# A change to a kernel

A Trainium2 kernel in raw Bass. Each change is traced through the code before it is run; then its result is given, and at the end why.

## The inputs

From the reference program:

~~~python
kernel_name = 'mk_gnn_ffn_d1_gnn_r8_933d51'
~~~

The reference program's inputs, by name, type and shape:

~~~text
x: float32 [1250, 512]
src: int32 [20000]
dst: int32 [20000]
L0_gnn_W_self: float32 [512, 512]
L0_gnn_W_neigh: float32 [512, 512]
L0_gnn_b: float32 [512]
L0_ffn_w_gate: float32 [1408, 512]
L0_ffn_w_up: float32 [1408, 512]
L0_ffn_w_down: float32 [512, 1408]
~~~

## The kernel

This version passes the check below. Parts that the changes do not touch are left out, as marked.

~~~python
from contextlib import ExitStack
import concourse.bass as bass
from concourse import mybir
F32 = mybir.dt.float32
F32R = mybir.dt.float32r
BF16 = mybir.dt.bfloat16
U16 = mybir.dt.uint16
I32 = mybir.dt.int32
ALU = mybir.AluOpType
ACT = mybir.ActivationFunctionType
P = 128
WIN = 50
ROUND = 12582912.0
LN_EPS = 1e-5
NORM_EPS = 1e-12
Q_EPS = 1e-5
SLOPE = 0.01
def gnn_ffn(nc, x, src, dst, w_self, w_neigh, bias, w_gate, w_up, w_down, out):
    N, D = x.shape
    E = src.shape[0]
    F = w_gate.shape[0]
    TP = 125
    NT = N // TP
    KD = D // P
    NF = F // P
    NC = -(-E // P)
    NCP = 160
    EPD = E // N
    SC = 5
    NB = 1 + NC // SC
    LASTB = N - WIN
    WINS = [(0, 14), (4, 22), (11, 31), (18, 40), (24, 50)]
    WINS_0 = [(0, 14), (4, 30)]
    WINS_N = [(8, 31), (17, 38), (26, 45), (35, 50), (45, 50)]
    HOTW = NT * max(b - a for a, b in WINS)
    assert (N, D, E, F) == (TP * NT, 512, EPD * N, 1408) and NC == 157 == 2 + SC * (NB - 1) and NT * WIN <= 512
    HOT = 7
    RW = 4 * P
    RAWS = 4
    DEG = [(0, 3), (3, 6), (6, NT)]
    DEG_SLOT = [36, 57]
    DEG_BLOCKS = [11, 20]
    CHECK, FLAG = 20, 27
    DEG_COL = 500
    TQ = 126
    CT = [(0, 3), (3, 6), (6, NT)]
    CW = 512
# ... lines 48 to 58 left out
    def place(name, shape, dt, region, offset=0):
        return nc.alloc_sbuf_tensor_at(name, shape, dt, offset=at[region] + offset)
    def small(name, shape, dt):
        width = {F32: 4, F32R: 4, I32: 4, BF16: 2, U16: 2}[dt]
        for n in shape[1:]:
            width *= n
        o = used["small"]
        used["small"] = o + -(-width // 32) * 32
        assert used["small"] <= 13184, 0
        return place(name, shape, dt, "small", o)
    x_sb = place("x_sb", [TP, NT, D], F32, "x")
    tq_gu = place("tq_gu", [P, 2 * NF, D], BF16, "tq_gu")
    tq_d = place("tq_d", [P, KD, F], BF16, "tq_d")
# ... lines 72 to 77 left out
    SB, SBS = 8, 3
    hot_src = place("hot_src", [P, SBS, SB, P], BF16, "tq_d")
    MAGS = 2
# ... lines 81 to 84 left out
    offs = [SBS * SB * P * 2] + [9472 + sum(-(-2 * n // 32) * 32 for n in wide[1:j]) for j in range(1, SC)]
    iota_w = [place(f"iota_w{j}", [P, wide[j]], U16, "tq_d", offs[j]) for j in range(SC)]
    assert offs[0] + 2 * wide[0] <= 6656 and offs[-1] + 2 * wide[-1] <= KD * F * 2
    row19, row20, row21 = (i * D * 2 for i in (19, 20, 21))
    win_lo = place("win_lo", [P, NCP], F32, "tq_gu", row19)
    win_hi = place("win_hi", [P, NCP], F32, "tq_gu", row20)
    rel = place("rel", [P, NCP], F32, "tq_gu", row21)
    base_f = place("base_f", [P, NB], F32, "tq_gu", row19 + 640)
    base_i = place("base_i", [P, NB], I32, "tq_gu", row19 + 768)
    gap_w = place("gap_w", [P, NB - 1], F32, "tq_gu", row20 + 640)
    least = place("least", [P, NB - 1], F32, "tq_gu", row20 + 768)
    gap = place("gap", [P, NB - 1], F32, "tq_gu", row21 + 640)
    gap_ok = place("gap_ok", [P, NB - 1], F32, "tq_gu", row21 + 768)
    inside = place("inside", [P, 2], F32, "tq_gu", row21 + 896)
    y_hi = place("y_hi", [TP, NT, D], F32R, "y")
    y_lo = place("y_lo", [TP, NT, D], F32R, "y", NT * D * 4)
    a_t = place("a_t", [TP, NT, N], F32R, "a")
# ... lines 102 to 121 left out
    ones_r = small("ones_r", [P, 2], F32R)
    eps = small("eps", [P, 1], F32)
    iota = small("iota", [P, 512], U16)
# ... lines 125 to 127 left out
    src_lo = small("src_lo", [P, NCP], F32)
    key = small("key", [P, NCP], F32)
    tmp = small("tmp", [P, NCP], F32)
    flag = small("flag", [P, 1], I32)
    bias_b = small("bias_b", [P, D], F32)
    absum = small("absum", [P, 132], F32)
    nscale = small("nscale", [P, 132], F32)
    thr = small("thr", [P, 132], F32)
    bn = small("bn", [P, NT, 6], F32)
    mv = small("mv", [P, NT, 2], F32)
    sd = small("sd", [P, NT], F32)
    rs = small("rs", [P, NT], F32)
# ... lines 140 to 151 left out
    xn = place("xn", [TQ, 2, D], F32, "xn")
    with ExitStack() as ctx:
        bank = [ctx.enter_context(nc.psum_tensor(f"bank{i}", [P, 512], F32)) for i in range(8)]
        def bf(i):
            return bank[i][:, :].bitcast(BF16)
        def sem(name):
            return ctx.enter_context(nc.semaphore(name))
        const_done = sem("const_done")
        edges_in = sem("edges_in")
        LN_GROUPS = [(0, 1), (1, 2), (2, 4), (4, NT)]
# ... lines 162 to 164 left out
        bias_in = sem("bias_in")
# ... lines 166 to 173 left out
        normed = sem("normed")
        xn_T = sem("xn_T")
        xnT_done = sem("xnT_done")
        y_ready = sem("y_ready")
        z_ready = sem("z_ready")
        yhi_done = sem("yhi_done")
        ylo_done = sem("ylo_done")
        z_out = sem("z_out")
        src_wide = sem("src_wide")
        hot_made = sem("hot_made")
        hot_used = sem("hot_used")
        zeroed = sem("zeroed")
# ... lines 186 to 193 left out
        ternary = sem("ternary")
        SLOTS = 8 * NT
        FIRST = 6
        def chunks_in(slot):
            def upto(s):
                return 0 if s < FIRST else min(NC, -(-NC * (s - FIRST + 1) // (SLOTS - FIRST)))
            return range(upto(slot - 1), upto(slot))
        first_chunk = [0] + [2 + SC * (k - 1) for k in range(1, NB)]
        last_chunk = [c - 1 for c in first_chunk[1:]] + [NC - 1]
        def window(c):
            k = max(k for k in range(NB) if first_chunk[k] <= c)
            return k, *(WINS_0 if k == 0 else WINS_N if k == NB - 1 else WINS)[c - first_chunk[k]]
        def chunk_used(c):
            k = window(c)[0]
            return (block_done, k + 1) if c == last_chunk[k] else (hot_used, c + 1 - k)
        def blocks_ending(slot):
            return [k for k in range(NB) if last_chunk[k] in chunks_in(slot)]
# ... lines 211 to 222 left out
        JOBS = len(job_load)
        load_end = [sum(n for _, n in loads[:l + 1]) for l in range(len(loads))]
        assert JOBS == 3 * NF * KD
        def tq_of(j):
            if j < 2 * NF * KD:
                return tq_gu[:, j // KD, (j % KD) * P:(j % KD + 1) * P]
            o, f = down_order[j - 2 * NF * KD]
            return tq_d[:, o, f * P:(f + 1) * P]
        def raw_of(j):
            l, i = job_load[j]
            return raw[:, l % RAWS, i * P:(i + 1) * P]
        def mag_of(j):
            l, i = job_load[j]
            return (mag_early if l < LOADS1 else mag_late)[:, l % MAGS, i * P:(i + 1) * P]
        LOADS1 = 2 * NF + 3
        JOBS1 = load_end[LOADS1 - 1]
        def jobs_in(slot, lag):
            def upto(s):
                return max(0, min(JOBS1, -(-JOBS1 * (s - lag + 1) // (SLOTS - 16))))
            return range(upto(slot - 1), upto(slot))
        GB, GC = 50, 32
        GK, GQ = N // GB, NCP // GC
# ... lines 245 to 265 left out
        def x1_bank(t):
            return bank[t % 2 if t < 7 else 7]
        xhi_done = sem("xhi_done")
        xlo_done = sem("xlo_done")
        NL = len(loads) - LOADS1
        def down_jobs(n):
            lo, hi = (LOADS1 + max(0, min(NL, 3 * i // 2)) for i in (n, n + 1))
            return range(load_end[lo - 1], load_end[hi - 1])
        UNITS = [(0, 0), (0, 1), (1, 0), (1, 1), (0, 2), (1, 2)]
        UNITS += [(f, c) for f in range(2, NF - 3) for c in range(3)] + [(f, c) for c in (2, 0, 1) for f in range(NF - 3, NF)]
        NU = len(UNITS)
# ... lines 277 to 280 left out
        LAG = 3
        TURN = ["G0", "U0", "D1", "G1", "U1", "D2", "G2", "U2", "D3", "G3", "U3", "D0"]
        def by_act(u, what):
            if what == "O":
                return u in (6, 8, 0, 1)
            return what in ("G0", "U0") or what in ("D1", "D3")[:2 if u < NU - 1 else 0]
        def width(u):
            a, b = CT[UNITS[u][1]]
            return (b - a) * TQ
        def before(u):
            f, c = UNITS[u]
            return unit.get((f - 1, c))
        turn_of = {}
        pieces = []
        FINAL = [unit[NF - 1, c] for c in (2, 0, 1)]
# ... lines 296 to 307 left out
        RING = [2, 6, 1, 0, 4, 3, 5]
# ... lines 309 to 347 left out
        def sg_of(u):
            return (sg[:, u % 2, :] if u < NU - 1 else bank[7])[:, 0:width(u)]
        def hh_of(u):
            return (hh[:, u % 2, :] if u < NU - 1 else bank[7])[:, 0:width(u)]
        def took_sem(u, what):
            return act_took if by_act(u, what) else dve_took
        def bank_of(u, what):
            return bank[RING[index[u, what] % len(RING)]]
        def nodes_of(u):
            a, b = CT[UNITS[u][1]]
            return slice(a * TQ, b * TQ)
        def job_of(u, what):
            f, k = UNITS[u][0], int(what[1])
            return {"G": KD * f + k, "U": KD * (NF + f) + k, "D": 2 * KD * NF + down_order.index((k, f))}[what[0]]
        def general_dve(dve, any_outside):
            with dve.If(any_outside):
                dve.wait_ge(block_out, NB - 1)
                dve.wait_ge(block_done, NB)
                dve.sem_inc(gen_out, 1)
                with dve.Fori(0, GK) as k:
                    with dve.Fori(0, GQ) as q:
                        cs = bass.ds(q * GC, GC)
                        dve.drain()
                        nc.vector.tensor_scalar(tmp[:, 0:GC], dst_f[:, cs], blk0[:, bass.ds(k, 1)], None, ALU.subtract)
                        dve.drain()
                        nc.vector.tensor_scalar(win0[:, 0:GC], tmp[:, 0:GC], 0.0, None, ALU.is_ge)
                        dve.drain()
                        nc.vector.scalar_tensor_tensor(out=win0[:, 0:GC], in0=tmp[:, 0:GC], scalar=float(GB - 1),
                                                       in1=win0[:, 0:GC], op0=ALU.is_le, op1=ALU.mult)
                        nc.vector.scalar_tensor_tensor(out=key[:, 0:GC], in0=src_hi[:, cs], scalar=float(GB),
                                                       in1=tmp[:, 0:GC], op0=ALU.mult, op1=ALU.add)
                        dve.drain()
                        nc.vector.scalar_tensor_tensor(out=tmp[:, 0:GC], in0=key[:, 0:GC], scalar=1.0, in1=win0[:, 0:GC],
                                                       op0=ALU.add, op1=ALU.mult)
                        dve.drain()
                        nc.vector.tensor_scalar(key[:, 0:GC], tmp[:, 0:GC], 1.0, None, ALU.subtract)
                        dve.drain()
                        nc.vector.tensor_copy(tmp[:, 0:GC], src_lo[:, cs])
                        dve.drain()
                        done = (k * GQ + q) * GC
                        for j in range(GC):
                            dve.wait_ge(gen_used, 1 + done + j)
                            nc.vector.tensor_scalar(src_gen[:, 0:TP], iota[:, 0:TP], tmp[:, j:j + 1], None, ALU.is_equal)
                            nc.vector.tensor_scalar(hot_gen[:, 0:NT * GB], iota[:, 0:NT * GB], key[:, j:j + 1], None,
                                                    ALU.is_equal).then_inc(gen_hot, 1)
                    dve.wait_ge(gen_used, 1 + (k + 1) * (GQ * GC))
                    for s in range(NT):
                        last = nc.vector.tensor_scalar(a_t[:, s, bass.ds(k * GB, GB)], bank[7][0:TP, s * GB:(s + 1) * GB],
                                                       1.0, None, ALU.mult)
                    last.then_inc(gen_out, 1)
                for c, (a, b) in enumerate(DEG[:2]):
                    dve.wait_ge(gen_sum, c + 1)
                    nc.vector.tensor_copy(deg_row[:, 0:(b - a) * TP], bank[7][0:2, 0:(b - a) * TP]).then_inc(gen_taken, 1)
                dve.wait_ge(gen_sum, 3)
        def degree_row(c):
            a, b = DEG[c]
            n = (b - a) * TP + (b - a) % 2
            for s in range(NT):
                last = nc.tensor.matmul(bank[7][0:2, 0:n], ones_r[0:TP, :], a_t[:, s, a * TP:a * TP + n],
                                        start=s == 0, stop=s == NT - 1)
            return last
        def degree_columns(c):
            a, b = DEG[c]
            for t in range(a, b):
                last = nc.tensor.matmul(bank[7][0:TP, DEG_COL + t:DEG_COL + t + 1], deg_row[0:1, (t - a) * TP:(t - a + 1) * TP],
                                        ones[0:1, 0:1], start=True, stop=True, skip_group_check=True)
            return last
# ... lines 415 to 437 left out
        def _(sp):
            def load_x(g):
                a, b = LN_GROUPS[g]
                rows = x[a * TP:b * TP, :].rearrange("(t p) d -> p t d", p=TP)
                sp.dma_start(x_sb[0:112, a:b, :], rows[0:112]).then_inc(x_in[g], 16)
                sp.dma_start(x_sb[112:TP, a:b, :], rows[112:TP]).then_inc(x_in[g], 16)
# ... lines 444 to 446 left out
            for i, v in enumerate((src, dst)):
                sp.dma_start(e_i[:, 2 * i, :], v[0:P * P].rearrange("(c e) -> c e", e=P)).then_inc(edges_in, 16)
                n = E // P - P
                sp.dma_start(e_i[0:n, 2 * i + 1, :], v[P * P:(P + n) * P].rearrange("(c e) -> c e", e=P)).then_inc(edges_in, 16)
                sp.dma_start(e_i[n:n + 1, 2 * i + 1, 0:E - (P + n) * P],
                             v[(P + n) * P:E].rearrange("(c e) -> c e", c=1)).then_inc(edges_in, 16)
            load_x(1)
            sp.dma_start(w_sb[:, :, D:2 * D], w_self.rearrange("(k p) n -> p k n", p=P)).then_inc(w_self_in, 16)
            load_x(2)
            load_x(3)
            sp.dma_start(bias_b[:, :], bias.rearrange("(a n) -> a n", a=1).to_broadcast([P, D])).then_inc(bias_in, 16)
            for l, (w, n) in enumerate(loads):
                if l >= RAWS:
                    sp.wait_ge(ternary, load_end[l - RAWS])
                sp.dma_start(raw[:, l % RAWS, 0:n * P], w).then_inc(raw_in[l % RAWS], 16)
            for t, what in pieces:
                if what == "O":
# ... lines 464 to 472 left out
        def _(pool):
# ... lines 474 to 483 left out
            nc.gpsimd.iota(blk0[:], pattern=[[GB, GK]], base=0, channel_multiplier=0,
                           allow_small_or_imprecise_dtypes=True).then_inc(const_done, 1)
            nc.gpsimd.memset(ones[:], 1.0).then_inc(const_done, 1)
            nc.gpsimd.memset(eps[:], LN_EPS).then_inc(const_done, 1)
            nc.gpsimd.memset(xn[:], 0.0).then_inc(const_done, 1)
            for j, (lo, hi) in enumerate(WINS):
                nc.gpsimd.iota(iota_w[j][:], pattern=[[WIN, NT], [1, hi - lo]], base=lo, channel_multiplier=0,
                               allow_small_or_imprecise_dtypes=True).then_inc(rows_set, 1)
            nc.gpsimd.memset(a_t[:, :, LASTB:N].bitcast(F32), 0.0).then_inc(zeroed, 1)
            nc.gpsimd.memset(base_f[:, 0:1], 0.0).then_inc(zeroed, 1)
            nc.gpsimd.memset(base_f[:, NB - 1:NB], float(LASTB)).then_inc(zeroed, 1)
            for k, wins in ((0, WINS_0), (NB - 1, WINS_N)):
                for j, (lo, hi) in enumerate(wins):
                    c = first_chunk[k] + j
                    nc.gpsimd.memset(win_lo[:, c:c + 1], float(lo)).then_inc(rows_set, 1)
                    nc.gpsimd.memset(win_hi[:, c:c + 1], float(hi - 1)).then_inc(rows_set, 1)
            for j, (lo, hi) in enumerate(WINS):
                cs = slice(first_chunk[1] + j, first_chunk[NB - 1], SC)
# ... lines 502 to 509 left out
            def scales_of(l):
                js = slice(load_end[l] - loads[l][1], load_end[l])
                pool.wait_ge(abs_done, load_end[l])
                nc.gpsimd.tensor_scalar(thr[:, js], absum[:, js], 0.5 / P, 0.5 * Q_EPS, ALU.mult, ALU.add).then_inc(scales, 1)
# ... lines 514 to 518 left out
            def add_down(u, what):
                p = (u, what)
                o, slot = stage[p]
                pool.wait_ge(act_took, took[p])
                if (before(u), what) in added:
                    pool.wait_ge(d_added, added[before(u), what])
                to = acc[:, int(what[1]), nodes_of(u)]
                nc.gpsimd.tensor_tensor(to, to, d_one[:, o, slot, 0:width(u)], ALU.add).then_inc(d_added, 1)
# ... lines 527 to 554 left out
        def _(act):
            def layernorm_root(g, ready, var, sdev, done):
                a, b = g
                act.wait_ge(ready, b)
                nc.scalar.activation(sdev[0:TP, a:b], var[0:TP, a:b, 1], ACT.Sqrt, bias=eps[0:TP, :]).then_inc(done, 1)
            def spread_src(b):
                if b >= SBS:
                    act.wait_ge(*chunk_used(SB * (b - SBS + 1) - 1))
                n = min(SB, NC - SB * b)
                nc.scalar.activation(hot_src[:, b % SBS, 0:n, 0:TP],
                                     src_lo[:, SB * b:SB * b + n, None].to_broadcast([P, n, TP]), ACT.Copy).then_inc(src_wide, 1)
            def batches_in(slot):
                cs = chunks_in(slot + 3)
                return [c // SB for c in cs if c % SB == 0]
            def abs_of(j):
                l, i = job_load[j]
                act.wait_ge(raw_in[l % RAWS], 16 * (l // RAWS + 1))
                if i == 0 and l >= MAGS:
                    act.wait_ge(ternary, load_end[l - MAGS])
                if j == JOBS1:
                    act.wait_ge(rdeg_done, 1)
                nc.scalar.activation(mag_of(j), raw_of(j), ACT.Abs, accum_out=absum[:, j:j + 1]).then_inc(abs_done, 1)
            def degree_out(c):
                n = (DEG[c][1] - DEG[c][0]) * TP
                act.wait_ge(deg_rows, c + 1)
                nc.scalar.activation(deg_row[:, 0:n], bank[7][0:2, 0:n], ACT.Copy).then_inc(deg_row_out, 1)
            act.wait_ge(const_done, 11)
            for slot in range(SLOTS + 8):
                t, i = divmod(slot, 8)
                if slot == FIRST - 3:
                    act.wait_ge(prep, 5)
                if slot == FIRST + 1:
                    act.wait_ge(prep, 9)
# ... lines 588 to 592 left out
                if slot == 0:
                    nc.scalar.activation(nrm[:, 0:1], eps[:], ACT.Sqrt)
                    layernorm_root(LN_GROUPS[0], stats, mv, sd, root)
                    act.wait_ge(xn_T, 1)
                    nc.scalar.activation(xnT[:, 0, 0:KD * TP], bank[3][:, 0:KD * TP], ACT.Copy).then_inc(xnT_done, 1)
                    layernorm_root(LN_GROUPS[1], stats, mv, sd, root)
                if slot == 6:
                    layernorm_root(LN_GROUPS[2], stats, mv, sd, root)
                if slot == 11:
                    layernorm_root(LN_GROUPS[3], stats, mv, sd, root)
                if i == 6 and t < NT:
                    act.wait_ge(y_ready, t + 1)
                    nc.scalar.activation(y_hi[:, t, :], bank[4 + t % 2][0:TP, :], ACT.Copy).then_inc(yhi_done, 1)
                if i == 5 and t + 1 < NT:
                    act.wait_ge(xn_T, t + 2)
                    nc.scalar.activation(xnT[:, t + 1, 0:KD * TP], bank[3][:, 0:KD * TP], ACT.Copy).then_inc(xnT_done, 1)
                if slot < SLOTS:
                    for j in jobs_in(slot, 6):
                        abs_of(j)
                    for k in blocks_ending(slot):
                        if k == NB - 1:
                            continue
                        act.wait_ge(block_done, k + 1)
                        if k == 0:
                            act.wait_ge(zeroed, 3)
                            to, cols = a_t[:, :, 0:WINS_0[-1][1]], slice(0, WINS_0[-1][1])
                        else:
                            act.wait_ge(block_out, k)
                            to, cols = a_t[:, :, 1:N][:, :, bass.ds(bases[k], WIN - 1)], slice(1, WIN)
                        nc.scalar.activation(to, bank[k % 3][0:TP, 0:NT * WIN].rearrange("p (s d) -> p s d", d=WIN)[:, :, cols],
                                             ACT.Copy).then_inc(block_out, 1)
                    if slot - 1 in DEG_SLOT:
                        degree_out(DEG_SLOT.index(slot - 1))
            def root_of(t):
                act.wait_ge(stats1, t + 1)
                nc.scalar.activation(sd1[0:TP, t:t + 1], mv1[0:TP, t:t + 1, 1], ACT.Sqrt, bias=eps[0:TP, :]).then_inc(root1, 1)
            def normalize1(t):
                act.wait_ge(rstd1, 2 * t + 2)
                if t >= 2:
                    act.wait_ge(x1n_T, t - 1)
                nc.scalar.activation(xn[0:TP, t % 2, :], x_sb[:, t, :], ACT.Identity, bias=shift[0:TP, t:t + 1],
                                     scale=rs1[0:TP, t:t + 1]).then_inc(normed1, 1)
            def x1_high(t):
                act.wait_ge(x1n_T, t + 1)
                if t == 8:
                    act.wait_ge(ternary, JOBS)
                nc.scalar.activation(x1_hi[:, t, :, :].rearrange("p k s -> p (k s)"), x1_bank(t)[:, 0:KD * TQ],
                                     ACT.Copy).then_inc(xhi_done, 1)
            def ternary_out(f, down):
                act.wait_ge(t_ready, turn_T["T", f, down] + 1)
                if 2 <= f < NF - 1:
                    act.wait_ge(piece_ready, index[last_of[f - 2], "D0" if down else "U3"] + 1)
                if not down:
                    nc.scalar.activation(t_gu[:, t_slot[f], :, :].rearrange("p a d -> p (a d)"), bf(7)[:, 0:2 * D],
                                         ACT.Sign).then_inc(t_done, 1)
                else:
                    nc.scalar.activation(t_d[:, t_slot[f], :], bf(7)[:, 0:D], ACT.Sign).then_inc(t_done, 1)
            for n in range(NT):
                if n == NT - 1:
                    act.wait_ge(n_ready, NT)
                    ternary_out(0, 0)
# ... lines 654 to 668 left out
                        normalize1(n - 2)
                if n == 0:
                    degree_out(2)
                for j in down_jobs(n):
                    abs_of(j)
            def take(u, what, to):
                if took[u, what] == 1:
                    act.wait_ge(nscales, 1)
                act.wait_ge(piece_ready, index[u, what] + 1)
                j = job_of(u, what)
                nc.scalar.activation(to, bank_of(u, what)[:, 0:width(u)], ACT.Copy, scale=nscale[:, j:j + 1]).then_inc(act_took, 1)
            for n in range(NU + LAG):
                if n < NU:
# ... lines 682 to 736 left out
        def _(dve):
            steps = [0]
            def link(ins):
                steps[0] += 1
                ins.then_inc(prep, 1)
                dve.wait_ge(prep, steps[0])
            def normalize(t):
                if t >= 2:
                    dve.wait_ge(xn_T, t - 1)
                nc.vector.tensor_scalar(xn[0:TP, t % 2, :], x_sb[:, t, :], mv[0:TP, t, 0:1], rs[0:TP, t:t + 1],
                                        ALU.subtract, ALU.mult).then_inc(normed, 1)
            def statistics(g):
                dve.wait_ge(x_in[LN_GROUPS.index(g)], 32)
                for t in range(*g):
                    nc.vector.bn_stats(bn[0:TP, t, :], x_sb[:, t, :]).then_inc(bn_done, 1)
                for t in range(*g):
                    dve.wait_ge(bn_done, t + 1)
                    nc.vector.bn_aggr(mv[0:TP, t, :], bn[0:TP, t, :]).then_inc(stats, 1)
            def reciprocals(i):
                a, b = LN_GROUPS[i]
                dve.wait_ge(root, i + 1)
                nc.vector.reciprocal(rs[0:TP, a:b], sd[0:TP, a:b]).then_inc(rstd, 1)
                dve.wait_ge(rstd, i + 1)
            def ternary_of(j):
                dve.wait_ge(scales, job_load[j][0] + 1)
                nc.vector.scalar_tensor_tensor(out=tq_of(j), in0=mag_of(j), scalar=thr[:, j:j + 1], in1=raw_of(j),
                                               op0=ALU.is_gt, op1=ALU.mult).then_inc(ternary, 1)
            dve.wait_ge(const_done, 11)
            nc.vector.tensor_copy(ones_r[:], ones[:, 0:2]).then_inc(prep, 1)
            steps[0] += 1
            statistics(LN_GROUPS[0])
# ... lines 768 to 775 left out
            link(nc.vector.tensor_scalar(tmp[:], srcs, (TP - 1) / 2, 1.0 / TP, ALU.subtract, ALU.mult))
            link(nc.vector.tensor_scalar(src_hi[:], tmp[:], ROUND, ROUND, ALU.add, ALU.subtract))
            link(nc.vector.scalar_tensor_tensor(out=src_lo[:], in0=src_hi[:], scalar=-float(TP), in1=srcs, op0=ALU.mult, op1=ALU.add))
            dve.wait_ge(zeroed, 3)
            link(nc.vector.tensor_scalar(base_f[:, 1:NB - 1], firsts[:, first_chunk[1]:first_chunk[NB - 1]:SC], float(LASTB), 0.0,
                                         ALU.min, ALU.max))
            nc.vector.tensor_copy(rel[:, 0:first_chunk[1]], dsts[:, 0:first_chunk[1]]).then_inc(prep, 1)
            steps[0] += 1
            link(nc.vector.tensor_tensor(rel[:, first_chunk[1]:NC].rearrange("p (k j) -> p k j", j=SC),
# ... lines 785 to 817 left out
            def join(k):
                dve.wait_ge(block_out, min(k + 1, NB - 1))
                if k == NB - 1:
                    dve.wait_ge(block_done, NB)
                cols = slice(0, 1) if k < NB - 1 else slice(WINS_N[0][0], WIN)
                to = a_t[:, :, bass.ds(bases[k], 1)] if k < NB - 1 else a_t[:, :, LASTB + WINS_N[0][0]:N]
                nc.vector.tensor_tensor(to, bank[k % 3][0:TP, 0:NT * WIN].rearrange("p (s d) -> p s d", d=WIN)[:, :, cols],
                                        to.bitcast(F32), ALU.add).then_inc(joined, 1)
            for slot in range(SLOTS + 8):
                t, i = divmod(slot, 8)
                if slot == 5:
                    statistics(LN_GROUPS[2])
                if slot == 7:
                    reciprocals(2)
                if slot == 10:
                    statistics(LN_GROUPS[3])
                if slot == 12:
                    reciprocals(3)
                if i == 0 and 1 <= t and t + 1 < NT:
                    normalize(t + 1)
                if i == 1 and 1 <= t <= NT:
                    dve.wait_ge(z_ready, t)
                    if t == 1:
                        dve.wait_ge(bias_in, 16)
                    nc.vector.tensor_tensor(z[:, t - 1, :], bank[6][0:TP, :], bias_b[0:TP, :], ALU.add).then_inc(z_out, 1)
                if i == 2 and 1 <= t <= NT:
                    dve.wait_ge(yhi_done, t)
                    if t - 1 == NT - MAGS:
                        dve.wait_ge(ternary, JOBS1)
                    nc.vector.tensor_tensor(y_lo[:, t - 1, :], bank[4 + (t - 1) % 2][0:TP, :],
                                            y_hi[:, t - 1, :].bitcast(F32), ALU.subtract).then_inc(ylo_done, 1)
                if slot < SLOTS:
                    for c in chunks_in(slot + 1):
                        if c % SB == 0:
                            b, n = c // SB, min(SB, NC - c)
                            dve.wait_ge(src_wide, b + 1)
                            nc.vector.tensor_tensor(hot_src[:, b % SBS, 0:n, 0:TP], iota[:, None, 0:TP].to_broadcast([P, n, TP]),
                                                    hot_src[:, b % SBS, 0:n, 0:TP], ALU.is_equal)
                        if c >= HOT:
                            dve.wait_ge(*chunk_used(c - HOT))
                        k, lo, hi = window(c)
# ... lines 859 to 873 left out
                if slot == FLAG:
                    dve.wait_ge(edges_T, 2)
                    nc.vector.tensor_scalar(flag[:], bank[7][:, 0:1], float(E + P * (NB - 1)), None, ALU.is_lt).then_inc(checked, 1)
                    dve.wait_ge(checked, 2)
                    any_outside = dve.value_load(flag[0:1, 0:1])
                for j in jobs_in(slot, 10):
                    ternary_of(j)
            general_dve(dve, any_outside)
            def inverse_degrees(a, b, columns, step):
                dve.wait_ge(deg_ready, columns)
                nc.vector.tensor_scalar(rs[0:TP, a:b], bank[7][0:TP, DEG_COL + a:DEG_COL + b], 1.0, None, ALU.max).then_inc(rdeg_done, 1)
                dve.wait_ge(rdeg_done, step + 1)
                nc.vector.reciprocal(rdeg[0:TP, a:b], rs[0:TP, a:b]).then_inc(rdeg_done, 1)
                dve.wait_ge(rdeg_done, step + 2)
            inverse_degrees(0, DEG[1][1], 2, 0)
            def neighbour_sum(t):
                dve.wait_ge(n_ready, t + 1)
                dve.wait_ge(z_out, t + 1)
                nc.vector.scalar_tensor_tensor(out=z[:, t, :], in0=bank[4 + t % 2][0:TP, :], scalar=rdeg[0:TP, t:t + 1],
                                               in1=z[:, t, :], op0=ALU.mult, op1=ALU.add).then_inc(hsum, 1)
            def leak(t):
                dve.wait_ge(hsum, t + 1)
                nc.vector.scalar_tensor_tensor(out=z[:, t, :], in0=z[:, t, :], scalar=SLOPE, in1=z[:, t, :],
                                               op0=ALU.mult, op1=ALU.max).then_inc(leaky, 1)
# ... lines 898 to 911 left out
            def shift1(t):
                dve.wait_ge(root1, t + 1)
                nc.vector.reciprocal(rs1[0:TP, t:t + 1], sd1[0:TP, t:t + 1]).then_inc(rstd1, 1)
                dve.wait_ge(rstd1, 2 * t + 1)
                nc.vector.scalar_tensor_tensor(out=shift[0:TP, t:t + 1], in0=mv1[0:TP, t, 0:1], scalar=-1.0, in1=rs1[0:TP, t:t + 1],
                                               op0=ALU.mult, op1=ALU.mult).then_inc(rstd1, 1)
            def x1_low(t):
                dve.wait_ge(xhi_done, t + 1)
                nc.vector.tensor_tensor(x1_lo[:, t, 0:KD * TQ], x1_bank(t)[:, 0:KD * TQ],
                                        x1_hi[:, t, :, :].rearrange("p k s -> p (k s)").bitcast(F32),
                                        ALU.subtract).then_inc(xlo_done, 1)
            for n in range(NT):
                neighbour_sum(n)
                if n >= 1:
                    residual(n - 1, between=n)
                else:
                    leak(n)
                if n >= 2:
                    shift1(n - 2)
                if n >= 4:
                    x1_low(n - 4)
                for j in down_jobs(n - 1):
                    ternary_of(j)
                if n == 2:
                    inverse_degrees(DEG[2][0], DEG[2][1], 3, 2)
            shift1(NT - 2)
            x1_low(6)
            def take(u, what):
                w, k, j = width(u), int(what[1]), job_of(u, what)
                to = {"G": g_acc[:, u % 2, 0:w], "U": u_acc[:, u % 2, 0:w], "D": acc[:, k, nodes_of(u)]}[what[0]]
                if took[u, what] == 1:
                    dve.wait_ge(nscales, 1)
                dve.wait_ge(piece_ready, index[u, what] + 1)
                if what in ("G1", "U1"):
                    dve.wait_ge(act_took, took[u, what[0] + "0"])
                elif what[0] != "D":
                    dve.wait_ge(dve_took, took[u, what[0] + str(k - 1)])
                elif (before(u), what) in added:
                    dve.wait_ge(d_added, added[before(u), what])
                elif UNITS[u][0]:
                    dve.wait_ge(dve_took, took[before(u), what])
                if what[0] == "D" and UNITS[u][0] == 0:
                    nc.vector.tensor_scalar(to, bank_of(u, what)[:, 0:w], nscale[:, j:j + 1], None, ALU.mult).then_inc(dve_took, 1)
                else:
                    nc.vector.scalar_tensor_tensor(out=to, in0=bank_of(u, what)[:, 0:w], scalar=nscale[:, j:j + 1], in1=to,
                                                   op0=ALU.mult, op1=ALU.add).then_inc(dve_took, 1)
            def low_of_h(u):
                w = width(u)
                dve.wait_ge(hhi_done, u + 1)
                dve.wait_ge(hlo_done, u)
                nc.vector.tensor_tensor(h_lo[:, u % h_slots, 0:w], hh_of(u), h_hi[:, u % h_slots, 0:w].bitcast(F32),
                                        ALU.subtract).then_inc(hlo_done, 1)
# ... lines 964 to 989 left out
        def _(pe):
            def transpose_xn(t, ready, to, done, n=TP):
                pe.wait_ge(ready, t + 1)
                for k in range(KD):
                    last = nc.tensor.transpose(to[:, k * n:(k + 1) * n], xn[0:n, t % 2, k * P:(k + 1) * P], ident[0:n, 0:n])
                last.then_inc(done, 1)
# ... lines 996 to 1010 left out
            for slot in range(SLOTS):
# ... lines 1012 to 1040 left out
                k, half = i % 4, i // 4
                to = bank[6 if half else 4 + t % 2]
                last = nc.tensor.matmul(to[0:TP, :], xnT[:, t, k * TP:(k + 1) * TP], w_sb[:, k, half * D:(half + 1) * D],
                                        start=k == 0, stop=k == KD - 1)
                if k == KD - 1:
                    last.then_inc(z_ready if half else y_ready, 1)
                if i == 4 and t + 1 < NT:
                    transpose_xn(t + 1, normed, bank[3], xn_T)
# ... lines 1049 to 1057 left out
                    pe.wait_ge(deg_row_out, c + 1)
                    degree_columns(c).then_inc(deg_ready, 1)
            def ternary_in(f, down):
                pe.wait_ge(ternary, JOBS if down else JOBS1)
                if not down:
                    for a in range(2):
                        for k in range(KD):
                            last = nc.tensor.transpose(bf(7)[:, a * D + k * P:a * D + (k + 1) * P],
                                                       tq_gu[:, a * NF + f, k * P:(k + 1) * P], ident_b[:])
                else:
                    for o in range(KD):
                        last = nc.tensor.transpose(bf(7)[:, o * P:(o + 1) * P], tq_d[:, o, f * P:(f + 1) * P], ident_b[:])
                last.then_inc(t_ready, 1)
# ... lines 1071 to 1097 left out
            def through_bank7(e):
                i = through7.index(e)
                if through7[i - 1][0] == "T":
                    pe.wait_ge(t_done, turn_T[through7[i - 1]] + 1)
                else:
                    pe.wait_ge(xlo_done, through7[i - 1][1] + 1)
                if e[0] == "T":
                    ternary_in(e[1], e[2])
                else:
                    transpose_xn(e[1], normed1, bank[7], x1n_T, TQ)
# ... lines 1108 to 1149 left out
_INS = ["x", "src", "dst", "L0_gnn_W_self", "L0_gnn_W_neigh", "L0_gnn_b", "L0_ffn_w_gate", "L0_ffn_w_up", "L0_ffn_w_down"]
def kernel(**inputs):
# ... lines 1152 to 1156 left out
    for name in _INS:
        a = np.ascontiguousarray(inputs[name])
        arrays[f"in_{name}"] = a
        args.append(nc.dram_tensor(f"in_{name}", a.shape, mybir.dt.from_np(a.dtype), kind="ExternalInput").ap())
    shape = arrays["in_x"].shape
    args.append(nc.dram_tensor("out_x", shape, F32, kind="ExternalOutput").ap())
# ... lines 1163 to 1166 left out
~~~

## The check

Each version is built for the chip and then run in the instruction-level simulator with its race detector on. The run must end, and the outputs must be finite and agree with the reference within bounds. A version can fail by a data race, a semaphore race, a deadlock, NaN or inf, wrong values, a read of memory that it has not written, or a refusal by the build. The simulator fills memory that was never written with NaN and refuses most reads of bytes that still belong to an earlier tile.

## Change 1, to the kernel above

~~~diff
--- before.py
+++ after.py
@@ -35,6 +35,8 @@
     HOTW = NT * max(b - a for a, b in WINS)
     assert (N, D, E, F) == (TP * NT, 512, EPD * N, 1408) and NC == 157 == 2 + SC * (NB - 1) and NT * WIN <= 512
     HOT = 7
+    LOADS1 = 18
+    PHASE = [5, 4, 3, 2, 2, 0, 0, 0, 0, 0]
     RW = 4 * P
     RAWS = 4
     DEG = [(0, 3), (3, 6), (6, NT)]
@@ -85,17 +87,23 @@
     offs = [SBS * SB * P * 2] + [9472 + sum(-(-2 * n // 32) * 32 for n in wide[1:j]) for j in range(1, SC)]
     iota_w = [place(f"iota_w{j}", [P, wide[j]], U16, "tq_d", offs[j]) for j in range(SC)]
     assert offs[0] + 2 * wide[0] <= 6656 and offs[-1] + 2 * wide[-1] <= KD * F * 2
-    row19, row20, row21 = (i * D * 2 for i in (19, 20, 21))
-    win_lo = place("win_lo", [P, NCP], F32, "tq_gu", row19)
-    win_hi = place("win_hi", [P, NCP], F32, "tq_gu", row20)
-    rel = place("rel", [P, NCP], F32, "tq_gu", row21)
-    base_f = place("base_f", [P, NB], F32, "tq_gu", row19 + 640)
-    base_i = place("base_i", [P, NB], I32, "tq_gu", row19 + 768)
-    gap_w = place("gap_w", [P, NB - 1], F32, "tq_gu", row20 + 640)
-    least = place("least", [P, NB - 1], F32, "tq_gu", row20 + 768)
-    gap = place("gap", [P, NB - 1], F32, "tq_gu", row21 + 640)
-    gap_ok = place("gap_ok", [P, NB - 1], F32, "tq_gu", row21 + 768)
-    inside = place("inside", [P, 2], F32, "tq_gu", row21 + 896)
+    assert LOADS1 <= 2 * NF - 4
+    bias_f = place("bias_f", [33, D], F32, "tq_gu", 18 * D * 2)
+    win_lo = place("win_lo", [P, NCP], F32, "tq_gu", 20 * D * 2)
+    win_hi = place("win_hi", [P, NCP], F32, "tq_gu", 20 * D * 2 + 640)
+    rel = place("rel", [P, NCP], F32, "tq_gu", 20 * D * 2 + 1280)
+    base_f = place("base_f", [P, NB], F32, "tq_gu", 20 * D * 2 + 1920)
+    REP = 32
+    src_rep = place("src_rep", [P, SBS, SB, REP], BF16, "tq_d", 6656)
+    spare = 6656 + SBS * SB * REP * 2
+    base_i = place("base_i", [P, NB], I32, "tq_d", spare)
+    gap_w = place("gap_w", [P, NB - 1], F32, "tq_d", spare + 128)
+    least = place("least", [P, NB - 1], F32, "tq_d", spare + 256)
+    gap = place("gap", [P, NB - 1], F32, "tq_d", spare + 384)
+    gap_ok = place("gap_ok", [P, NB - 1], F32, "tq_d", spare + 512)
+    inside = place("inside", [P, 2], F32, "tq_d", spare + 640)
+    shift0 = place("shift0", [P, NT], F32, "tq_d", spare + 672)
+    assert spare + 672 + 4 * NT <= 9472
     y_hi = place("y_hi", [TP, NT, D], F32R, "y")
     y_lo = place("y_lo", [TP, NT, D], F32R, "y", NT * D * 4)
     a_t = place("a_t", [TP, NT, N], F32R, "a")
@@ -129,7 +137,7 @@
     key = small("key", [P, NCP], F32)
     tmp = small("tmp", [P, NCP], F32)
     flag = small("flag", [P, 1], I32)
-    bias_b = small("bias_b", [P, D], F32)
+    bias_r = small("bias_r", [P, D], F32R)
     absum = small("absum", [P, 132], F32)
     nscale = small("nscale", [P, 132], F32)
     thr = small("thr", [P, 132], F32)
@@ -179,6 +187,8 @@
         yhi_done = sem("yhi_done")
         ylo_done = sem("ylo_done")
         z_out = sem("z_out")
+        bias_set = sem("bias_set")
+        shifted = sem("shifted")
         src_wide = sem("src_wide")
         hot_made = sem("hot_made")
         hot_used = sem("hot_used")
@@ -234,11 +244,10 @@
         def mag_of(j):
             l, i = job_load[j]
             return (mag_early if l < LOADS1 else mag_late)[:, l % MAGS, i * P:(i + 1) * P]
-        LOADS1 = 2 * NF + 3
         JOBS1 = load_end[LOADS1 - 1]
         def jobs_in(slot, lag):
             def upto(s):
-                return max(0, min(JOBS1, -(-JOBS1 * (s - lag + 1) // (SLOTS - 16))))
+                return max(0, min(JOBS1, -(-JOBS1 * (s - lag + 1) // (SLOTS - lag - 12))))
             return range(upto(slot - 1), upto(slot))
         GB, GC = 50, 32
         GK, GQ = N // GB, NCP // GC
@@ -268,9 +277,10 @@
         xhi_done = sem("xhi_done")
         xlo_done = sem("xlo_done")
         NL = len(loads) - LOADS1
-        def down_jobs(n):
-            lo, hi = (LOADS1 + max(0, min(NL, 3 * i // 2)) for i in (n, n + 1))
-            return range(load_end[lo - 1], load_end[hi - 1])
+        assert sum(PHASE) == NL
+        def late_jobs(n):
+            lo = LOADS1 + sum(PHASE[:n])
+            return range(load_end[lo - 1], load_end[lo + PHASE[n] - 1])
         UNITS = [(0, 0), (0, 1), (1, 0), (1, 1), (0, 2), (1, 2)]
         UNITS += [(f, c) for f in range(2, NF - 3) for c in range(3)] + [(f, c) for c in (2, 0, 1) for f in range(NF - 3, NF)]
         NU = len(UNITS)
@@ -454,7 +464,9 @@
             sp.dma_start(w_sb[:, :, D:2 * D], w_self.rearrange("(k p) n -> p k n", p=P)).then_inc(w_self_in, 16)
             load_x(2)
             load_x(3)
-            sp.dma_start(bias_b[:, :], bias.rearrange("(a n) -> a n", a=1).to_broadcast([P, D])).then_inc(bias_in, 16)
+            sp.wait_ge(zeroed, 4)
+            for r in (0, 32):
+                sp.dma_start(bias_f[r:r + 1, :], bias.rearrange("(a n) -> a n", a=1)).then_inc(bias_in, 16)
             for l, (w, n) in enumerate(loads):
                 if l >= RAWS:
                     sp.wait_ge(ternary, load_end[l - RAWS])
@@ -490,6 +502,7 @@
                 nc.gpsimd.iota(iota_w[j][:], pattern=[[WIN, NT], [1, hi - lo]], base=lo, channel_multiplier=0,
                                allow_small_or_imprecise_dtypes=True).then_inc(rows_set, 1)
             nc.gpsimd.memset(a_t[:, :, LASTB:N].bitcast(F32), 0.0).then_inc(zeroed, 1)
+            nc.gpsimd.memset(bias_f[:], 0.0).then_inc(zeroed, 1)
             nc.gpsimd.memset(base_f[:, 0:1], 0.0).then_inc(zeroed, 1)
             nc.gpsimd.memset(base_f[:, NB - 1:NB], float(LASTB)).then_inc(zeroed, 1)
             for k, wins in ((0, WINS_0), (NB - 1, WINS_N)):
@@ -561,10 +574,10 @@
                 if b >= SBS:
                     act.wait_ge(*chunk_used(SB * (b - SBS + 1) - 1))
                 n = min(SB, NC - SB * b)
-                nc.scalar.activation(hot_src[:, b % SBS, 0:n, 0:TP],
-                                     src_lo[:, SB * b:SB * b + n, None].to_broadcast([P, n, TP]), ACT.Copy).then_inc(src_wide, 1)
+                nc.scalar.activation(src_rep[:, b % SBS, 0:n, :],
+                                     src_lo[:, SB * b:SB * b + n, None].to_broadcast([P, n, REP]), ACT.Copy).then_inc(src_wide, 1)
             def batches_in(slot):
-                cs = chunks_in(slot + 3)
+                cs = chunks_in(slot + 4)
                 return [c // SB for c in cs if c % SB == 0]
             def abs_of(j):
                 l, i = job_load[j]
@@ -581,7 +594,7 @@
             act.wait_ge(const_done, 11)
             for slot in range(SLOTS + 8):
                 t, i = divmod(slot, 8)
-                if slot == FIRST - 3:
+                if slot == FIRST - 4:
                     act.wait_ge(prep, 5)
                 if slot == FIRST + 1:
                     act.wait_ge(prep, 9)
@@ -600,21 +613,29 @@
                     layernorm_root(LN_GROUPS[2], stats, mv, sd, root)
                 if slot == 11:
                     layernorm_root(LN_GROUPS[3], stats, mv, sd, root)
+                if i == 0 and 1 <= t and t + 1 < NT:
+                    act.wait_ge(shifted, 1 if t + 1 < LN_GROUPS[3][0] else 2)
+                    act.wait_ge(xn_T, t)
+                    nc.scalar.activation(xn[0:TP, (t + 1) % 2, :], x_sb[:, t + 1, :], ACT.Identity, bias=shift0[0:TP, t + 1:t + 2],
+                                         scale=rs[0:TP, t + 1:t + 2]).then_inc(normed, 1)
                 if i == 6 and t < NT:
                     act.wait_ge(y_ready, t + 1)
                     nc.scalar.activation(y_hi[:, t, :], bank[4 + t % 2][0:TP, :], ACT.Copy).then_inc(yhi_done, 1)
+                if i == 2 and 1 <= t <= NT:
+                    act.wait_ge(z_ready, t)
+                    nc.scalar.activation(z[:, t - 1, :], bank[6][0:TP, :], ACT.Copy).then_inc(z_out, 1)
                 if i == 5 and t + 1 < NT:
                     act.wait_ge(xn_T, t + 2)
                     nc.scalar.activation(xnT[:, t + 1, 0:KD * TP], bank[3][:, 0:KD * TP], ACT.Copy).then_inc(xnT_done, 1)
                 if slot < SLOTS:
-                    for j in jobs_in(slot, 6):
+                    for j in jobs_in(slot, 10):
                         abs_of(j)
                     for k in blocks_ending(slot):
                         if k == NB - 1:
                             continue
                         act.wait_ge(block_done, k + 1)
                         if k == 0:
-                            act.wait_ge(zeroed, 3)
+                            act.wait_ge(zeroed, 4)
                             to, cols = a_t[:, :, 0:WINS_0[-1][1]], slice(0, WINS_0[-1][1])
                         else:
                             act.wait_ge(block_out, k)
@@ -647,6 +668,8 @@
                                          ACT.Sign).then_inc(t_done, 1)
                 else:
                     nc.scalar.activation(t_d[:, t_slot[f], :], bf(7)[:, 0:D], ACT.Sign).then_inc(t_done, 1)
+            for j in late_jobs(0):
+                abs_of(j)
             for n in range(NT):
                 if n == NT - 1:
                     act.wait_ge(n_ready, NT)
@@ -669,8 +692,9 @@
                         normalize1(n - 2)
                 if n == 0:
                     degree_out(2)
-                for j in down_jobs(n):
-                    abs_of(j)
+                if n < NT - 1:
+                    for j in late_jobs(n + 1):
+                        abs_of(j)
             def take(u, what, to):
                 if took[u, what] == 1:
                     act.wait_ge(nscales, 1)
@@ -741,8 +765,6 @@
                 ins.then_inc(prep, 1)
                 dve.wait_ge(prep, steps[0])
             def normalize(t):
-                if t >= 2:
-                    dve.wait_ge(xn_T, t - 1)
                 nc.vector.tensor_scalar(xn[0:TP, t % 2, :], x_sb[:, t, :], mv[0:TP, t, 0:1], rs[0:TP, t:t + 1],
                                         ALU.subtract, ALU.mult).then_inc(normed, 1)
             def statistics(g):
@@ -757,6 +779,10 @@
                 dve.wait_ge(root, i + 1)
                 nc.vector.reciprocal(rs[0:TP, a:b], sd[0:TP, a:b]).then_inc(rstd, 1)
                 dve.wait_ge(rstd, i + 1)
+            def shift0_of(i):
+                a, b = LN_GROUPS[i]
+                nc.vector.scalar_tensor_tensor(out=shift0[0:TP, a:b], in0=mv[0:TP, a:b, 0], scalar=-1.0, in1=rs[0:TP, a:b],
+                                               op0=ALU.mult, op1=ALU.mult).then_inc(shifted, 1)
             def ternary_of(j):
                 dve.wait_ge(scales, job_load[j][0] + 1)
                 nc.vector.scalar_tensor_tensor(out=tq_of(j), in0=mag_of(j), scalar=thr[:, j:j + 1], in1=raw_of(j),
@@ -776,7 +802,7 @@
             link(nc.vector.tensor_scalar(tmp[:], srcs, (TP - 1) / 2, 1.0 / TP, ALU.subtract, ALU.mult))
             link(nc.vector.tensor_scalar(src_hi[:], tmp[:], ROUND, ROUND, ALU.add, ALU.subtract))
             link(nc.vector.scalar_tensor_tensor(out=src_lo[:], in0=src_hi[:], scalar=-float(TP), in1=srcs, op0=ALU.mult, op1=ALU.add))
-            dve.wait_ge(zeroed, 3)
+            dve.wait_ge(zeroed, 4)
             link(nc.vector.tensor_scalar(base_f[:, 1:NB - 1], firsts[:, first_chunk[1]:first_chunk[NB - 1]:SC], float(LASTB), 0.0,
                                          ALU.min, ALU.max))
             nc.vector.tensor_copy(rel[:, 0:first_chunk[1]], dsts[:, 0:first_chunk[1]]).then_inc(prep, 1)
@@ -827,19 +853,20 @@
                 t, i = divmod(slot, 8)
                 if slot == 5:
                     statistics(LN_GROUPS[2])
+                if slot == 6:
+                    dve.wait_ge(bias_in, 32)
+                    nc.vector.tensor_copy(bias_r[0:33, :], bias_f[:, :]).then_inc(bias_set, 1)
+                    dve.wait_ge(bias_set, 1)
+                    nc.vector.tensor_tensor(bias_r[32:33, :], bias_f[32:33, :], bias_r[32:33, :].bitcast(F32),
+                                            ALU.subtract).then_inc(bias_set, 1)
                 if slot == 7:
                     reciprocals(2)
+                    shift0_of(2)
                 if slot == 10:
                     statistics(LN_GROUPS[3])
                 if slot == 12:
                     reciprocals(3)
-                if i == 0 and 1 <= t and t + 1 < NT:
-                    normalize(t + 1)
-                if i == 1 and 1 <= t <= NT:
-                    dve.wait_ge(z_ready, t)
-                    if t == 1:
-                        dve.wait_ge(bias_in, 16)
-                    nc.vector.tensor_tensor(z[:, t - 1, :], bank[6][0:TP, :], bias_b[0:TP, :], ALU.add).then_inc(z_out, 1)
+                    shift0_of(3)
                 if i == 2 and 1 <= t <= NT:
                     dve.wait_ge(yhi_done, t)
                     if t - 1 == NT - MAGS:
@@ -847,12 +874,14 @@
                     nc.vector.tensor_tensor(y_lo[:, t - 1, :], bank[4 + (t - 1) % 2][0:TP, :],
                                             y_hi[:, t - 1, :].bitcast(F32), ALU.subtract).then_inc(ylo_done, 1)
                 if slot < SLOTS:
-                    for c in chunks_in(slot + 1):
+                    for c in chunks_in(slot + 2):
                         if c % SB == 0:
                             b, n = c // SB, min(SB, NC - c)
                             dve.wait_ge(src_wide, b + 1)
-                            nc.vector.tensor_tensor(hot_src[:, b % SBS, 0:n, 0:TP], iota[:, None, 0:TP].to_broadcast([P, n, TP]),
-                                                    hot_src[:, b % SBS, 0:n, 0:TP], ALU.is_equal)
+                            nc.vector.tensor_tensor(
+                                hot_src[:, b % SBS, 0:n, :].rearrange("p n (a r) -> p n a r", r=REP),
+                                iota[:, None, 0:P].rearrange("p n (a r) -> p n a r", r=REP).to_broadcast([P, n, P // REP, REP]),
+                                src_rep[:, b % SBS, 0:n, None, :].to_broadcast([P, n, P // REP, REP]), ALU.is_equal)
                         if c >= HOT:
                             dve.wait_ge(*chunk_used(c - HOT))
                         k, lo, hi = window(c)
@@ -876,7 +905,7 @@
                     nc.vector.tensor_scalar(flag[:], bank[7][:, 0:1], float(E + P * (NB - 1)), None, ALU.is_lt).then_inc(checked, 1)
                     dve.wait_ge(checked, 2)
                     any_outside = dve.value_load(flag[0:1, 0:1])
-                for j in jobs_in(slot, 10):
+                for j in jobs_in(slot - 4, 10):
                     ternary_of(j)
             general_dve(dve, any_outside)
             def inverse_degrees(a, b, columns, step):
@@ -920,6 +949,8 @@
                 nc.vector.tensor_tensor(x1_lo[:, t, 0:KD * TQ], x1_bank(t)[:, 0:KD * TQ],
                                         x1_hi[:, t, :, :].rearrange("p k s -> p (k s)").bitcast(F32),
                                         ALU.subtract).then_inc(xlo_done, 1)
+            for j in late_jobs(0):
+                ternary_of(j)
             for n in range(NT):
                 neighbour_sum(n)
                 if n >= 1:
@@ -928,14 +959,14 @@
                     leak(n)
                 if n >= 2:
                     shift1(n - 2)
-                if n >= 4:
-                    x1_low(n - 4)
-                for j in down_jobs(n - 1):
-                    ternary_of(j)
+                if n >= 3:
+                    x1_low(n - 3)
+                if n < NT - 1:
+                    for j in late_jobs(n + 1):
+                        ternary_of(j)
                 if n == 2:
                     inverse_degrees(DEG[2][0], DEG[2][1], 3, 2)
             shift1(NT - 2)
-            x1_low(6)
             def take(u, what):
                 w, k, j = width(u), int(what[1]), job_of(u, what)
                 to = {"G": g_acc[:, u % 2, 0:w], "U": u_acc[:, u % 2, 0:w], "D": acc[:, k, nodes_of(u)]}[what[0]]
@@ -1041,7 +1072,12 @@
                 k, half = i % 4, i // 4
                 to = bank[6 if half else 4 + t % 2]
                 last = nc.tensor.matmul(to[0:TP, :], xnT[:, t, k * TP:(k + 1) * TP], w_sb[:, k, half * D:(half + 1) * D],
-                                        start=k == 0, stop=k == KD - 1)
+                                        start=k == 0, stop=not half and k == KD - 1)
+                if half and k == KD - 1:
+                    if t == 0:
+                        pe.wait_ge(bias_set, 2)
+                    last = nc.tensor.matmul(to[0:TP, :], ones_r[0:33, 0:1].to_broadcast([33, TP]), bias_r[0:33, :],
+                                            start=False, stop=True)
                 if k == KD - 1:
                     last.then_inc(z_ready if half else y_ready, 1)
                 if i == 4 and t + 1 < NT:
@@ -1058,7 +1094,7 @@
                     pe.wait_ge(deg_row_out, c + 1)
                     degree_columns(c).then_inc(deg_ready, 1)
             def ternary_in(f, down):
-                pe.wait_ge(ternary, JOBS if down else JOBS1)
+                pe.wait_ge(ternary, JOBS if down else 2 * NF * KD)
                 if not down:
                     for a in range(2):
                         for k in range(KD):
~~~

### Trace

1. The diff in order.
   - Constants: `LOADS1 = 18`, `PHASE`.
   - Scratch moves: `bias_f`, `win_lo`, `win_hi`, `rel` and `base_f` in `tq_gu`; `src_rep`, `base_i`, the `gap` group, `inside` and `shift0` in `tq_d`.
   - `bias_b` becomes `bias_r` (F32R). New semaphores are `bias_set` and `shifted`.
   - `jobs_in` has a new divisor. `late_jobs` replaces `down_jobs`.
   - SP: two one-row bias DMAs behind `zeroed` 4. Pool: one more `zeroed` memset.
   - ACT: `spread_src` narrowed and earlier, xn normalization of tiles 2 to 9, z evacuation of bank 6, later abs, reordered late abs.
   - DVE: bias split, `shift0_of`, four-dimensional `hot_src` compare, chunks at slot+2, ternary at slot-4, `x1_low(n - 3)`.
   - PE: a bias matmul into bank 6, and the `ternary_in` wait at 88.

2. Do the new placements overlap? With N = 1250, E = 20000: NT = 10, NB = 32, NF = 11. `bias_f` is 2048 bytes at 18432, ending at 20480. `win_lo` is 20480..21120, `win_hi` ends at 21760, `rel` at 22400, `base_f` at 22528 (22 rows of 1024). In `tq_d`, `hot_src` ends at 6144 and `iota_w0` at 6424. `src_rep` takes 3*8*32*2 = 1536 bytes, 6656..8192. `base_i` and the rest end at 8192+712 = 8904, below 9472. Named buffers do not overlap; other occupants in the omitted lines cannot be checked.

3. Does an early ternary overwrite them? Early loads 0..17 are 72 jobs, rows 0..17 of `tq_gu`, ending at byte 18432. No `tq_d` row is written early now. `late_jobs(0)` is loads 18..22, and DVE issues them after its slot loop. Last reader of `shift0` is ACT at slot 72; a late ternary waits `scales`, which needs `abs_done` from a later ACT instruction. Closed.

4. Can DVE wait on its own ternary? At slot 74 it waits `ternary` 72 before writing `y_lo[:, 8]`. `jobs_in(slot - 4, 10)` reaches 72 when slot-13 = 58, slot 71. ACT reaches it at slot 67. Closed.

5. Can ACT abs and DVE ternary cross? Abs of load l first runs at slot 10+floor(3.22 l) and needs ternary count 4(l-1), which DVE reaches at 14+floor(3.22 l - 4.03), the same slot or one earlier. In the former schedule, with 99 early jobs, it was the same slot or one later, so this wait is easier. DVE at slot s makes chunks of slot s+2 and needs the chunk seven back, which PE issues by about slot s-1. No cycle in the printed waits.

6. First trips of the chunks: `chunks_in(6)` is 0..2, 7 is 3,4, 8 is 5,6, 9 is 7,8. ACT writes batch 0 at slot 2, exactly where `FIRST - 4` waits `prep` 5. DVE takes it at slot 4. Batch 1 starts at chunk 8: ACT slot 5, DVE slot 7. A middle batch b waits chunk 8b-17, about eight slots behind chunk 8b, so near PE slot s-4. That wait also proves DVE finished reading `src_rep[b-3]`, because PE used the result, and frees the `hot_src` slot before DVE writes, through `src_wide`.

7. Is the compare right and legal? Column a*32+r of iota is compared with the same `src_lo` value in all 32 replicas, so the one-hot is unchanged; values up to 124 are exact in bf16. Operands have three free dims n, a, r, matching the three 3-D patterns that the Trainium skill's page on DVE scalar operands and state gives for the tensor-tensor form.

8. Bias. `zeroed` now counts four increments (a_t, bias_f, two base_f), and every printed waiter asks for 4. SP waits for it before DMA rows 0 and 32. DVE waits `bias_in` 32, copies 33 rows, waits `bias_set` 1, then writes row 32 as bias minus rounded bias. Rows 1..31 are zero, so ones times the 33 rows gives high plus low. PE waits `bias_set` 2 at slot 7; DVE gets there in slot 6, ahead of its `reciprocals(2)`. `ones_r` was covered by DVE's linked `prep` waits before the slot loop.

9. Is that matmul legal? K = 33 from partition 0, M = 125, N = 512 in one bank, `start=False` onto columns already written by the group. The moving width is even. The stationary operand has step 0 along columns; the Trainium skill's TensorE page gives a step range for fast weight load that includes 0, but does not say whether the builder adds a float32r rule. `a_t` is F32R with tiles of 125 columns, but its stationary use is in omitted lines. Some risk stays.

10. Is `normed` a semaphore race now that DVE and ACT both increment it? The PE wait for 2 needs DVE's two. ACT's first increment is at slot 8, after ACT passed `xn_T` 2 in slot 5, which requires PE to have passed `normed` 2. Ordered. The buffer: tile t+1 reuses the slot of tile t-1, and `xn_T` t says that one was transposed. `shifted` 1 comes at DVE slot 7, 2 at slot 12; tile 4 is needed at slot 24. x_sb and rs are ordered by `shifted`.

11. `rs` is overwritten by `inverse_degrees` after the loop. ACT's last read (slot 72) feeds tile 9, whose `yhi_done` 10 DVE waits at slot 82. Closed. `shift0` equals -mean*rstd, and Identity(scale*x+bias) is the same normalization.

12. z evacuation: ACT at 8t+2 waits `z_ready` t; PE rewrites bank 6 at 8t+4, with its guard in omitted lines. ACT's z follows the PE work it depends on. The last is slot 82, below 88. DVE reads z after `z_out`.

13. Late phase. NL must be 16: 22 gate/up loads plus 12 down loads minus 18 gives 16, provided the 11 jobs of each down group form three loads; the old split of three early down loads fits the 6656..9472 hole. ACT's first late abs waits `rdeg_done` 1, which needs only degree rows 0 and 1, so `degree_out(2)` coming later makes no cycle. PE's gate transpose at 88 is covered by jobs in order up to 92; down waits 132, reached at DVE n = 3.

14. `x1_low(n - 3)` at DVE step n waits `xhi_done` n-2. If ACT issued `x1_high(n - 3)` only in step n+1, step 3 could stick, since ACT's later steps need DVE's. That ACT placement is in omitted lines. The former tail `x1_low(6)` right after n = 9, and bank 7 starting at t = 7, fit ACT issuing n-3 in step n. Its prerequisites, `shift1(n - 2)` and the residual, precede `x1_low` on DVE. No fault is shown.

15. No printed line gives a certain fault. The riskiest new access is PE's read of `bias_r` and `ones_r`, closed by `pe.wait_ge(bias_set, 2)`. Leftover risks are the float32r broadcast operand, hidden aliases, and the `x1_high` placement. The forecast is a pass.

Verdict before the run: it passes the check (chance of passing: 75 in 100).

### Result

The version passed the check. It also gave the right result on a Trainium2 chip.

## Why change 1 passed

A near version deadlocked:

~~~text
DeadlockException: Deadlock detected!
simulate(): machine quiescent with 30 timeline(s) still parked — deadlock:
  core 0 I-1385: parked on SemWait { wait: SyncWait { sync_type: semaphore, id: 137, ant_name: Some("block_done"), wait_mode: sem_ge_imm, wait_value: Some(31), wait_reg: None }, receive_overhead_ns: 4 }
  core 0 I-191: parked on SemWait { wait: SyncWait { sync_type: semaphore, id: 142, ant_name: Some("ternary"), wait_mode: sem_ge_imm, wait_value: Some(72), wait_reg: None }, receive_overhead_ns: 0 }
[cut]
~~~

From that version to this one:

~~~diff
--- before.py
+++ after.py
@@ -248,5 +248,5 @@
         def jobs_in(slot, lag):
             def upto(s):
-                return max(0, min(JOBS1, -(-JOBS1 * (s - lag + 1) // (SLOTS - lag - 6))))
+                return max(0, min(JOBS1, -(-JOBS1 * (s - lag + 1) // (SLOTS - lag - 12))))
             return range(upto(slot - 1), upto(slot))
         GB, GC = 50, 32
~~~

The tightest place is the Vector queue waiting on its own work. At `t - 1 == NT - MAGS`, slot 74, it runs `dve.wait_ge(ternary, JOBS1)`, with `JOBS1` = 72. Only earlier `ternary_of` calls on that same queue can supply those counts, and the change delays them to `jobs_in(slot - 4, 10)`.

With divisor `SLOTS - lag - 12` = 58, `upto` reaches 72 at argument 67. That is Vector slot 71, three slots before the wait.

The near version has `SLOTS - lag - 6` = 64. There `upto` reaches 72 only at argument 73, Vector slot 77. At slot 74 just `ceil(72*60/64)` = 68 are issued, so the queue waits for instructions behind it.

The message fits. Vector stops before making the chunks of slot 74, having made 0 to 148. Block 30 ends at chunk 151, so `block_done` 31 never arrives, likely for ACT's `act.wait_ge(block_done, k + 1)`. I-191 on `ternary` 72 is likely Vector's wait or SP's raw-buffer wait for load 21; the message names no engine.

The kernel before the change also divided by 64, but its Vector call was `jobs_in(slot, 10)`, which reached its 99 jobs at slot 73. The deciding rule, that a queue cannot pass a wait fed only by its own later instructions, follows from the code and agrees with the message.

The trace in hindsight. The forecast was right. Step 4 decided it: 72 is reached at Vector slot 71, before the wait at 74, and both numbers recount correctly.

Two steps contain a false slot. Step 3 says "Last reader of `shift0` is ACT at slot 72", and step 11 says "ACT's last read (slot 72) feeds tile 9". The guard `t + 1 < NT` stops at t = 8, so tile 9 is normalized at slot 64. The ordering conclusions stand.

The pass settles step 9's doubt about the builder accepting the broadcast F32R operand; the chip result was also right. Step 14 guessed at the left-out placement of `x1_high`, and steps 2, 12 and 13 leaned on unseen aliases, the bank 6 guard and the load split. The pass shows none of these broke.

To carry over. When a software-pipelined schedule delays work on a queue, compute the slot where its last increment is issued and compare it with every wait for the full count on that same queue, divisor and lag included.
